# A change to a kernel

A Trainium2 kernel in raw Bass for eight cores. Each change is traced through the code before it is run; then its result is given, and at the end why.

## The inputs

From the reference program:

~~~python
kernel_name = 'mk_sandwich_d1_jaxref_4096_9d2f96'
def setup_inputs(seed: int = 0):
    np.random.seed(seed)
    _w = jnp.asarray
    def _L0_attn_setup():
        import jax, jax.numpy as jnp
        import numpy as np
        B, S, HID = (1, 2048, 4096)
        H, HK, D = (32, 8, 128)
        L = D // 4
        key = jax.random.key(seed)
        ks = jax.random.split(key, 7)
        s = 0.02
        return {'hidden_states': jax.random.normal(ks[0], (B, S, HID), jnp.float32), 'Wq': jax.random.normal(ks[1], (H * D, HID), jnp.float32) * s, 'Wk_down': jax.random.normal(ks[2], (HK * L, HID), jnp.float32) * s, 'Wv_down': jax.random.normal(ks[3], (HK * L, HID), jnp.float32) * s, 'Wk_up': jax.random.normal(ks[4], (HK * D, HK * L), jnp.float32) * s, 'Wv_up': jax.random.normal(ks[5], (HK * D, HK * L), jnp.float32) * s, 'Wo': jax.random.normal(ks[6], (HID, H * D), jnp.float32) * s}
    _L0_attn_in = _L0_attn_setup()
    def _L0_ffn_setup():
        import jax, jax.numpy as jnp
        import numpy as np
        N_EXPERTS = 28
        TOP_K = 2
        RANK = 8
        LORA_ALPHA = 16
        SCALING = LORA_ALPHA / RANK
        TEMP = 1.0
        key = jax.random.key(seed)
        ks = jax.random.split(key, 5)
        B, S, D_IN, D_OUT = (4, 2048, 4096, 4096)
        x = jax.random.normal(ks[0], (B, S, D_IN), dtype=jnp.float32)
        base_W = jax.random.normal(ks[1], (D_OUT, D_IN), dtype=jnp.float32) * (1.0 / np.sqrt(D_IN))
        gate_W = jax.random.normal(ks[2], (N_EXPERTS, D_IN), dtype=jnp.float32) * (1.0 / np.sqrt(D_IN))
        lora_A = jax.random.normal(ks[3], (N_EXPERTS, RANK, D_IN), dtype=jnp.float32) * (1.0 / np.sqrt(D_IN))
        lora_B = jax.random.normal(ks[4], (N_EXPERTS, D_OUT, RANK), dtype=jnp.float32) * 0.01
        return {'x': x, 'base_W': base_W, 'gate_W': gate_W, 'lora_A': lora_A, 'lora_B': lora_B}
    _L0_ffn_in = _L0_ffn_setup()
    _d = {
        "L0_attn_hidden_states": _L0_attn_in["hidden_states"],
        "L0_attn_Wq": _L0_attn_in["Wq"],
        "L0_attn_Wk_down": _L0_attn_in["Wk_down"],
        "L0_attn_Wv_down": _L0_attn_in["Wv_down"],
        "L0_attn_Wk_up": _L0_attn_in["Wk_up"],
        "L0_attn_Wv_up": _L0_attn_in["Wv_up"],
        "L0_attn_Wo": _L0_attn_in["Wo"],
        "L0_ffn_base_W": _L0_ffn_in["base_W"],
        "L0_ffn_gate_W": _L0_ffn_in["gate_W"],
        "L0_ffn_lora_A": _L0_ffn_in["lora_A"],
        "L0_ffn_lora_B": _L0_ffn_in["lora_B"],
    }
    _x0 = _d["L0_attn_hidden_states"]
    _d["L0_attn_hidden_states"] = jax.random.normal(jax.random.fold_in(jax.random.key(seed), 1), (2, 4096, 4096), dtype=_x0.dtype)
    del _x0
    return _d
~~~

## The kernel

This version passes the check below. Parts that the changes do not touch are left out, as marked.

~~~python
import math
import numpy as np
import concourse.bass as bass
import concourse.mybir as mybir
from concourse.bass_utils import run_bass_kernel_spmd
F32 = mybir.dt.float32
BF16 = mybir.dt.bfloat16
I32 = mybir.dt.int32
AF = mybir.ActivationFunctionType
AL = mybir.AluOpType
AX = mybir.AxisListType.X
SEQ = 4096
DM = 4096
EPS = 1e-5
SCALE = 1.0 / math.sqrt(128.0)
GSCALE = 2.0
NE = 28
KB = 1024
O_A = 16512
O_B = O_A + 64 * KB
O_C = O_B + 64 * KB
O_D = O_C + 32 * KB
O_E = O_D + 32 * KB
O_ONES, O_ID, O_B32, O_QRT, O_TRI, O_THR = O_E, O_E + 256, O_E + 512, O_E + 768, O_E + 832, O_E + 896
O_NCS = O_E + 928
O_SM = O_NCS + 160
O_BST = O_SM + 512
O_WS = O_BST + 384
O_R = O_WS + 1536
class T:
    pass
def tensors(nc):
    t = T()
    ein = lambda name, shape: nc.dram_tensor(name, shape, F32, kind="ExternalInput").ap()
# ... lines 35 to 46 left out
    t.OUT = nc.dram_tensor("OUT", [1024, DM], F32, kind="ExternalOutput").ap()
    t.RMD = nc.dram_tensor("RMD", [6, 2, 512], F32, kind="Internal").ap()
    internal = lambda name, shape, dt: nc.dram_tensor(name, shape, dt, kind="Internal").ap()
# ... lines 50 to 54 left out
    A = lambda name, shape, dt, off: nc.alloc_sbuf_tensor_at(name, shape, dt, offset=off)
# ... lines 56 to 107 left out
    t.PS = [nc.alloc_psum_tensor("ps%d" % i, [128, 1024], F32) for i in range(4)]
    S = nc.alloc_semaphore
# ... lines 110 to 147 left out
    t.w_ld = [S("w_ld%d" % i) for i in range(4)]
    t.w_mm = S("w_mm")
    t.y_mm, t.y_ev = S("y_mm"), S("y_ev")
    t.xa_ld = S("xa_ld")
# ... lines 152 to 162 left out
    t.outa_st = [S("outa_st0"), S("outa_st1")]
    t.outb_st = S("outb_st")
    return t
def bank(t, b):
    return t.PS[b // 2][:, (b % 2) * 512:(b % 2 + 1) * 512]
def bank16(t, b):
    return bank(t, b).bitcast(BF16)
class Piece:
    def __init__(self, kt, q0, off, strip):
        self.kt, self.q0, self.n, self.off, self.strip = kt, q0, 512 - q0, off, strip
def half_units(half):
    units = []
    if half == 1:
        for i in range(8):
            units.append([Piece(2 * i, 0, 0, False), Piece(2 * i + 1, 0, 512, False)])
    k0 = 16 * half
    banks = [[0]] + [[i, 16 - i] for i in range(1, 8)]
    for b in range(0, 8, 2):
        unit = []
        for j in range(2):
            off = j * 512
            for k in banks[b + j]:
                unit.append(Piece(k0 + k, 32 * k, off, True))
                off += 512 - 32 * k
        units.append(unit)
    units.append([Piece(k0 + 8, 256, 0, True)])
    return units
UNITS = half_units(0) + half_units(1)
NU = len(UNITS)
NU0 = 5
ZB = {6: (0, 4), 14: (5, 12), 17: (13, 17)}
NZ = len(ZB)
NSLOT = 3
NPR = 16
LAG = 5
MASKED = [any(p.strip for p in u) for u in UNITS]
NMASK = sum(MASKED)
def zbatch(n):
    h, u = divmod(n, NU)
    return h * NZ + sum(u > hi for lo, hi in ZB.values())
def masks_to(n):
    h, u = divmod(n, NU)
    return h * NMASK + sum(MASKED[:u + 1])
def z_plan(half):
    load, out, first = [0] * 4, [], [True] * 4
    units = UNITS[:NU0] if half == 0 else UNITS[NU0:]
    for unit in units:
        mine = []
        for p in unit:
            if half == 0 and p.kt == 0:
                for g in range(4):
                    mine.append([p, g, True, False])
                first = [False] * 4
                continue
            g = min(range(4), key=lambda x: (load[x], x))
            mine.append([p, g, first[g], False])
            load[g] += p.n
            first[g] = False
        out.append(mine)
    seen = [False] * 4
    for mine in reversed(out):
        for m in reversed(mine):
            if not seen[m[1]]:
                m[3] = seen[m[1]] = True
    return out
ZPLAN = z_plan(0) + z_plan(1)
def entries():
    out = []
    pre = [("V", 0, i) for i in range(8)]
    for g in range(8):
        items = []
        if g < 7:
            items += [("K", g + 1, i) for i in range(4)]
            p = g // 2 + 1
            if p < 4:
                items += [("V", p, (g % 2) * 4 + i) for i in range(4)]
        for uu in range(4 * NU):
            h, u = g * 4 + uu // NU, uu % NU
            out.append(("S", h, u))
            if h == 0 and u < 6:
                out += [pre.pop(0) for _ in range(2 if u < 2 else 1)]
            if u in (4, 8) and items and h > 0:
                out.append(items.pop(0))
        if g == 0:
            out += items
    return out
ENT = entries()
INDEX = {e: i for i, e in enumerate(ENT)}
S_NO = {}
for _e in ENT:
    if _e[0] == "S":
        S_NO[_e] = len(S_NO)
LATE = 3
def spreads():
    out = {}
    for h in range(32):
        out[INDEX["S", h, 6] + 2] = 2 * h
        out[INDEX["S", h, 17] + 2] = 2 * h + 1
    return out
SPREAD = spreads()
def half_steps():
    out = {}
    def put(j, *what):
        out.setdefault(j, []).append(what)
    for h in range(32):
        put(INDEX["S", h, 4] + 1, "o", h, 0)
        put(INDEX["S", h, 6] + LATE, "z", h, 0)
        put(INDEX["S", h, 17] + LATE, "o", h, 1)
        put(INDEX["S", h, 17] + LATE, "z", h, 1)
        e = INDEX["S", h, 6] + 2 + LATE
        put(e, "r", h, 0, 0)
        put(e + 1, "r", h, 0, 1)
        put(e + 2, "s", h, 0)
        e = INDEX["S", h, 17] + 2 + LATE
        put(e, "r", h, 1, 0)
        put(e + 2, "r", h, 1, 1)
        put(e + 3, "s", h, 1)
    return out
STEPS = half_steps()
def pass_of(stage, half, oc):
    return stage * 16 + half * 8 + oc
TRANS = {pass_of(st, 1 - st, 1 + k): (4 * st + k) for st in range(2) for k in range(4)}
LORA = {pass_of(0, 1, 5): 0, pass_of(1, 0, 5): 1}
def weight_stream():
    out, freed, used = [], [], 0
    for p in range(32):
        stage, oc = p // 16, p % 8
        for q in range(4):
            out.append(("WO" if stage == 0 else "BW", oc * 4 + q))
            if stage == 0 and q == 3:
                freed.append(("y_mm", 4 * (p + 1)))
            else:
                used += 1
                freed.append(("w_mm", used))
            if p in LORA and q == 0:
                out += [("AG", 0), ("AG", 1)]
                used += 1
                freed += [("w_mm", used), ("h_mm", LORA[p] + 1)]
    return out, freed
STREAM, FREED = weight_stream()
FIRST = {}
for _n, _e in enumerate(STREAM):
    if _e[0] != "AG":
        FIRST[(len(FIRST) // 4, len(FIRST) % 4)] = _n
RAW = 5
SUMS = list(range(RAW)) + [32, 33, 34, 35]
SUM_NO = {k: n for n, k in enumerate(SUMS)}
def gpsimd_program(nc, t):
    g = nc.gpsimd
    g.iota(t.IOTI[:, 0:32], pattern=[[4, 32]], base=0, channel_multiplier=-1)
    g.iota(t.IOTI[:, 32:160], pattern=[[1, 128]], base=0, channel_multiplier=-1)
    g.drain()
    g.tensor_copy(t.IOTF[:], t.IOTI[:])
    g.drain().then_inc(t.iota_rdy, 1)
    for qt in range(4):
        for hd in range(2):
            g.dma_start(out=t.WQ[hd][:, qt * 1024:(qt + 1) * 1024],
                        in_=t.WQ4[hd][:, qt * 1024:(qt + 1) * 1024]).then_inc(t.wqq_ld[qt * 2 + hd], 16)
        for k in range(4):
            p = qt * 4 + k
            g.dma_start(out=t.XT[:, p * 2048:(p + 1) * 2048], in_=t.XTO[p]).then_inc(t.xt_ld[p], 16)
    def wq_released(hd):
        if hd < RAW:
            g.wait_ge(t.cw_mm, SUM_NO[hd] + 1)
        g.wait_ge(t.qm_mm, hd + 1)
    for hd in range(2, 32):
        if hd >= 3:
            wq_released(hd - 3)
        g.dma_start(out=t.WQ[hd % 3][:], in_=t.WQ4[hd]).then_inc(t.wq_ld[hd % 3], 16)
        if 6 <= hd < 30:
            n = hd - 6
            g.wait_ge(t.sq_mm, 32)
            if n >= 2:
                g.wait_ge(t.tile_st, n - 1)
            g.dma_start(out=t.XS[n % 2][:], in_=t.XB[n]).then_inc(t.xs_ld[n % 2], 16)
        if 25 <= hd < 28:
            g.dma_start(out=t.WKV[hd - 25][:], in_=t.WKVD4[hd - 25]).then_inc(t.wkv_ld[hd - 25], 16)
    wq_released(29)
    g.dma_start(out=t.WKV[3][:], in_=t.WKVD4[3]).then_inc(t.wkv_ld[3], 16)
    for n in range(24):
        if n < 7:
            g.wait_ge(t.xo_mm, n + 1)
        else:
            m = n - 7
            if m % 4 < 3:
                g.wait_ge(t.xr_mm, (m // 4) * 3 + m % 4 + 1)
            else:
                g.wait_ge(t.kv_mm, 8 + 4 * (m // 4 + 1))
        g.dma_start(out=t.XR[n % 7][:], in_=t.XTB[n]).then_inc(t.xr_ld[n % 7], 16)
        if n == 6:
            g.wait_ge(t.kv_mm, 8)
            g.dma_start(out=t.WUP[:], in_=t.WKUV[:]).then_inc(t.wup_ld, 16)
    for n in range(32):
        g.dma_start(out=t.WOC[n], in_=t.WO[n]).then_inc(t.woc_st[n // 4], 16)
    for tile in range(8):
        g.dma_start(out=t.XOC[tile], in_=t.XOWN[tile * 128:(tile + 1) * 128, :]).then_inc(t.xoc_st, 16)
    for k in range(2):
        g.dma_start(out=t.AGC[k], in_=t.AG[k]).then_inc(t.agc_st, 16)
    for oc in range(8):
        g.dma_start(out=t.BMC[oc], in_=t.BM[oc]).then_inc(t.bmc_st, 16)
    for n in range(32):
        g.dma_start(out=t.BWC[n], in_=t.BW[n]).then_inc(t.bwc_st[n // 4], 16)
    g.wait_ge(t.xoc_st, 128)
    g.wait_ge(t.z_mm, 32 * NZ)
    def residual(tile):
        if tile > 0:
            g.wait_ge(t.x1_rdy, tile)
        g.dma_start(out=t.XRA[:], in_=t.XOC[tile]).then_inc(t.xa_ld, 16)
    def reload(tile):
        if tile < 2:
            g.wait_ge(t.x1_rdy, 8)
        else:
            g.wait_ge(t.out_rdy, 2 * (tile - 1))
        g.wait_ge(t.x1_st[tile], 16)
        g.dma_start(out=t.X1R[tile % 2][:], in_=t.X1D[tile]).then_inc(t.x1_ld[tile % 2], 16)
    def store(tile):
        for hf in range(2):
            g.wait_ge(t.out_rdy, 2 * tile + hf + 1)
            g.dma_start(out=t.OUT[tile * 128:(tile + 1) * 128, hf * 2048:(hf + 1) * 2048],
                        in_=t.OSTA[hf][:]).then_inc(t.outa_st[hf], 16)
    residual(0)
    for tile in range(4):
        residual(tile + 1)
        g.wait_ge(t.x1_rdy, tile + 1)
        g.dma_start(out=t.X1D[tile], in_=t.Y[tile][:]).then_inc(t.x1_st[tile], 16)
    for tile in range(5, 8):
        residual(tile)
    reload(0)
    reload(1)
    for tile in range(4):
        store(tile)
        if tile < 2:
            reload(tile + 2)
    for hf in range(2):
        g.wait_ge(t.outa_st[hf], 64)
def tensor_program(nc, t):
    pe = nc.tensor
    def chunk_sums(k, b):
        w = t.WQ[k % 3] if k < 32 else t.WKV[k - 32]
        for m in range(8):
            grp = m % 4
            mm = pe.matmul(bank(t, b)[grp * 32:(grp + 1) * 32, :], t.ONES[:, 0:32],
                           w[:, m * 512:(m + 1) * 512], start=(m < 4), stop=(m >= 4))
        mm.then_inc(t.cw_mm, 1)
    def column_sum(k, out):
        n = SUM_NO[k]
        pe.wait_ge(t.ws_rdy, n + 1)
        ws = t.WSH[:, (n % 2) * 256:(n % 2 + 1) * 256]
        pe.matmul(out, ws[:, 0:128], t.B32[:, 0:1], start=True, stop=False)
        pe.matmul(out, ws[:, 128:256], t.B32[:, 0:1], start=False, stop=True).then_inc(t.cs_mm, 1)
    def squares(c):
        pe.wait_ge(t.sq_rdy, c + 1)
        for e in range(2):
            mm = pe.matmul(bank(t, 6 + e), t.ONES[:], t.SQ[c % 4][:, e * 512:(e + 1) * 512],
                           start=(c == 0), stop=(c == 31))
        mm.then_inc(t.sq_mm, 1)
    pe.wait_ge(t.const_rdy, 1)
    for c in range(32):
        if c % 8 == 0:
            pe.wait_ge(t.wqq_ld[c // 8 * 2], 16)
            pe.wait_ge(t.wqq_ld[c // 8 * 2 + 1], 16)
        if c % 2 == 0:
            pe.wait_ge(t.xt_ld[c // 2], 16)
        for hd in range(2):
            for e in range(2):
                mm = pe.matmul(bank(t, 2 * hd + e), t.WQ[hd][:, c * 128:(c + 1) * 128],
                               t.XT[:, c * 1024 + e * 512:c * 1024 + (e + 1) * 512],
                               start=(c == 0), stop=(c == 31))
            if c == 31:
                mm.then_inc(t.qm_mm, 1)
        for e in range(2):
            mm = pe.matmul(bank(t, 4 + e), t.ONES[:],
                           t.XT[:, c * 1024 + e * 512:c * 1024 + (e + 1) * 512],
                           start=(c == 0), stop=(c == 31))
        if c == 31:
            mm.then_inc(t.own_mm, 1)
        if c > 0:
            squares(c - 1)
    squares(31)
    def q_product(hd, c, e):
        b0 = (4, 0, 2)[(hd - 2) % 3]
        return pe.matmul(bank(t, b0 + e), t.WQ[hd % 3][:, c * 128:(c + 1) * 128],
                         t.XT[:, c * 1024 + e * 512:c * 1024 + (e + 1) * 512],
                         start=(c == 0), stop=(c == 31))
    def q_ready(hd):
        pe.wait_ge(t.wq_ld[hd % 3], 16 * (hd // 3 + (1 if hd % 3 == 2 else 0)))
    pe.wait_ge(t.mean_rd, 1)
    q_ready(2)
    for c in range(32):
        for e in range(2):
            mm = q_product(2, c, e)
        if c == 31:
            mm.then_inc(t.qm_mm, 1)
        if c == 7:
            pe.wait_ge(t.var_rd, 1)
            chunk_sums(0, 6)
            chunk_sums(1, 7)
        if c == 23:
            column_sum(0, bank(t, 6)[:, 0:1])
            column_sum(1, bank(t, 7)[:, 0:1])
    pe.wait_ge(t.q_ev, 1)
    chunk_sums(2, 6)
    pe.wait_ge(t.q_ev, 2)
    q_ready(3)
    q_ready(4)
    for c in range(32):
        for hd in (3, 4):
            for e in range(2):
                mm = q_product(hd, c, e)
            if c == 31:
                mm.then_inc(t.qm_mm, 1)
            elif hd == 4:
                mm.then_inc(t.xt_mm, 1)
        if c == 7:
            column_sum(2, bank(t, 6)[:, 0:1])
            chunk_sums(3, 7)
        if c == 28:
            column_sum(3, bank(t, 7)[:, 0:1])
    pe.wait_ge(t.q_ev, 3)
    chunk_sums(4, 6)
    for half in range(2):
        for hd in (5, 6):
            if half == 0:
                pe.wait_ge(t.q_ev, hd - 2)
                q_ready(hd)
            for c in range(half * 16, half * 16 + 16):
                if hd == 5:
                    pe.wait_ge(t.xc_rdy, c + 1)
                for e in range(2):
                    mm = q_product(hd, c, e)
                if c == 31:
                    mm.then_inc(t.qm_mm, 1)
        if half == 0:
            column_sum(4, bank(t, 6)[:, 0:1])
    for hd in range(7, 32):
        pe.wait_ge(t.q_ev, hd - 2)
        q_ready(hd)
        for c in range(32):
            for e in range(2):
                mm = q_product(hd, c, e)
            if c == 31:
                mm.then_inc(t.qm_mm, 1)
            if hd >= 28 and c == 15:
                column_sum(hd + 4, bank(t, 6 + hd % 2)[:, 0:1])
        if 27 <= hd < 31:
            cg = hd - 27
            if cg >= 2:
                pe.wait_ge(t.ncs_rd, cg - 1)
            pe.wait_ge(t.wkv_ld[cg], 16)
            chunk_sums(32 + cg, 6 + cg % 2)
    def own_down(c, e, cg):
        mm = pe.matmul(bank(t, e * 4 + cg), t.WKV[cg][:, c * 128:(c + 1) * 128],
                       t.XT[:, c * 1024 + e * 512:c * 1024 + (e + 1) * 512],
                       start=(c == 0), stop=(c == 31))
        if c == 31:
            mm.then_inc(t.kv_mm, 1)
        return mm
    pe.wait_ge(t.q_ev, 31)
    for c in range(8):
        for e in range(2):
            for cg in range(2):
                own_down(c, e, cg)
    pe.wait_ge(t.q_ev, 33)
    pe.wait_ge(t.ncs_rd, 4)
    for c in range(8):
        for e in range(2):
            for cg in range(2, 4):
                mm = own_down(c, e, cg)
        if c % 4 == 3:
            mm.then_inc(t.xo_mm, 1)
    for c in range(8, 24):
        for e in range(2):
            for cg in range(4):
                mm = own_down(c, e, cg)
        if c % 4 == 3:
            mm.then_inc(t.xo_mm, 1)
    for e in range(2):
        for c in range(24, 32):
            for cg in range(4):
                mm = own_down(c, e, cg)
            if e == 1 and c == 27:
                mm.then_inc(t.xo_mm, 1)
    def k_item(a, b, ps):
        for j2 in range(2):
            for pair in range(2):
                kc = ((2 * b + j2) * 4 + pair) * 512
                mm = pe.matmul(ps[:, j2 * 512:(j2 + 1) * 512],
                               t.WUP[:, pair * 1024 + a * 128:pair * 1024 + (a + 1) * 128],
                               t.KCV[:, kc:kc + 512], start=(pair == 0), stop=(pair == 1))
        mm.then_inc(t.k_mm, 1)
    for i in range(6):
        for c in range(32):
            n = i * 4 + c // 8
            if c % 8 == 0:
                pe.wait_ge(t.xr_ld[n % 7], 16 * (n // 7 + 1))
            for cg in range(4):
                if c == 0:
                    pe.wait_ge(t.kv_ev, i * 4 + cg + 1)
                mm = pe.matmul(bank(t, (i % 2) * 4 + cg), t.WKV[cg][:, c * 128:(c + 1) * 128],
                               t.XR[n % 7][:, (c % 8) * 512:(c % 8 + 1) * 512],
                               start=(c == 0), stop=(c == 31))
                if c == 31:
                    mm.then_inc(t.kv_mm, 1)
            if c % 8 == 7 and c < 31:
                mm.then_inc(t.xr_mm, 1)
            if i == 5 and c in (15, 19, 23, 27):
                b = (c - 15) // 4
                if b == 0:
                    pe.wait_ge(t.wup_ld, 16)
                    pe.wait_ge(t.kv_ev, 28)
                if b >= 2:
                    pe.wait_ge(t.ka_ev, b - 1)
                k_item(0, b, t.PS[b % 2])
    def k_ready(a, n):
        pe.wait_ge(t.ka_ev, a * 4 + n)
    def v_ready(p, n):
        if p == 0:
            pe.wait_ge(t.va_ev, min(n, 4))
            if n > 4:
                pe.wait_ge(t.vd_ev, n - 4)
        else:
            pe.wait_ge(t.va_ev, 4 + (p - 1) * 8 + n)
    def slot_free(j):
        if j < 2:
            pe.wait_ge(t.ka_ev, 3 + j)
            return
# ... lines 589 to 662 left out
    def spread(m):
        pe.wait_ge(t.z_cp, m + 1)
        pe.matmul(bank(t, 7), t.B32[:], t.ZS[m % 2][:], start=True, stop=True).then_inc(t.n_mm, 1)
# ... lines 666 to 673 left out
    def wload(n):
        pe.wait_ge(t.w_ld[n % 4], 16 * (n // 4 + 1))
    def transposes(tile, b0):
        pe.wait_ge(t.x1_rdy, tile + 1)
        for k in range(4):
            for c8 in range(8):
                c = k * 8 + c8
                tp = pe.transpose(bank16(t, b0 + k)[:, c8 * 128:(c8 + 1) * 128],
                                  t.Y[tile][:, c * 128:(c + 1) * 128], t.IDENT[:])
            tp.then_inc(t.tp_mm, 1)
    def lora_rows(half, n, b0):
        pe.wait_ge(t.tpa_ev, 8 * half + 8)
        pe.wait_ge(t.tpv_ev, 8 * half + 8)
        for k in range(2):
# ... lines 688 to 694 left out
            if k == 0:
                mm.then_inc(t.w_mm, 1)
        mm.then_inc(t.h_mm, 1)
    def gated_rows(half, b0):
        pe.wait_ge(t.hs_rdy, half * 4 + 4)
        for tt in range(4):
            pe.transpose(bank16(t, b0)[:, 512 + tt * 128:512 + (tt + 1) * 128],
                         t.HS[tt][:, 0:128], t.IDENT[:])
            tp = pe.transpose(bank16(t, b0 + 1)[0:96, 512 + tt * 128:512 + (tt + 1) * 128],
                              t.HS[tt][:, 128:224], t.IDENT[:])
        tp.then_inc(t.hst_mm, 1)
# ... lines 706 to 721 left out
    def others_evicted(p):
        if p <= 16:
            pe.wait_ge(t.y_ev, 4 * p)
        else:
            pe.wait_ge(t.f_ev, 4 * (p - 16))
    def product(p, c, tt):
        half = p // 8 % 2
        q = (half * 32 + c) * 512 + tt * 128
        return pe.matmul(bank(t, p % 2 * 4 + tt), t.Q[:, q:q + 128],
                         t.W[FIRST[p, c // 8] % 4][:, (c % 8) * 512:(c % 8 + 1) * 512],
                         start=(c == 0), stop=(c == 31 and p < 16))
    def lora_out(p, tt):
        half, b = p // 8 % 2, (p - 16) % 2
        if tt == 0:
            pe.wait_ge(t.bm_ld[b], 16 * ((p - 16) // 2 + 1))
        q = half * 512 + tt * 128
        pe.matmul(bank(t, p % 2 * 4 + tt), t.HST[:, q:q + 128], t.BMS[b][:, 0:512], start=False, stop=False)
        pe.matmul(bank(t, p % 2 * 4 + tt), t.HST[0:96, 1024 + q:1024 + q + 128], t.BMS[b][0:96, 512:1024],
                  start=False, stop=True).then_inc(t.f_mm, 1)
    for p in range(31):
        other = (1 - p % 2) * 4
        for c in range(32):
# ... lines 744 to 755 left out
            if c % 8 == 7 and (c < 31 or p >= 16):
                mm.then_inc(t.w_mm, 1)
            if p in TRANS and c == 8:
                others_evicted(p)
# ... lines 760 to 821 left out
    def q_banks(hd):
        b0 = hd * 2 if hd < 2 else (4, 0, 2)[(hd - 2) % 3]
        v.wait_ge(t.qm_mm, hd + 1)
        return [bank(t, b0 + e) for e in range(2)]
# ... lines 826 to 840 left out
    def q_evict(hd):
        ps = q_banks(hd)
        for e in range(2):
            op = v.tensor_tensor(qv[:, :, hd, :, e], ps[e].rearrange("p (h i) -> p h i", h=2, i=256),
                                 t.ROWN[:, e * 512:(e + 1) * 512].rearrange("p (h i) -> p h i", h=2, i=256),
                                 AL.mult)
        op.then_inc(t.q_ev, 1)
    def centre(c):
        if c < 31:
            v.wait_ge(t.xt_mm, c + 1)
        else:
            v.wait_ge(t.qm_mm, RAW)
        x = t.XT[:, c * 1024:(c + 1) * 1024]
        v.tensor_tensor(x, x, t.MROWN[:], AL.subtract).then_inc(t.xc_rdy, 1)
# ... lines 855 to 868 left out
    def tile_factors(i):
        sm = t.SM[:, i * 20:(i + 1) * 20]
        mean = sm[:, 0:8].rearrange("p (t k) -> p t k", t=4, k=2)[:, :, 0]
        v.wait_ge(t.sd4_rdy, i + 1)
        v.reciprocal(sm[:, 12:16], sm[:, 8:12])
        v.drain()
        v.tensor_tensor(sm[:, 16:20], mean, sm[:, 12:16], AL.mult)
        v.drain().then_inc(t.rm_rdy, 1)
# ... lines 877 to 953 left out
    def item_evict(j, kind, a, b):
        if kind == "V" and a == 0 and b >= 4:
            v.wait_ge(t.v_mm, b + 1)
            v.tensor_copy(t.VF[0][:, b * 1024:(b + 1) * 1024], t.PS[j % NSLOT][:, 0:1024]).then_inc(t.vd_ev, 1)
# ... lines 958 to 989 left out
    def y_statistics(p):
        half, oc = p // 8, p % 8
        for tt in range(4):
            tile = half * 4 + tt
            v.wait_ge(t.y_ev, p * 4 + tt + 1)
            v.bn_stats(t.BSTY[:, tile * 48 + oc * 6:tile * 48 + oc * 6 + 6],
                       t.Y[tile][:, oc * 512:(oc + 1) * 512])
    def f_statistics(p, tt):
        half, oc = p // 8 % 2, p % 8
        tile = half * 4 + tt
        v.wait_ge(t.f_ev, (p - 16) * 4 + tt + 1)
        v.bn_stats(t.BSTY[:, tile * 48 + oc * 6:tile * 48 + oc * 6 + 6],
                   t.F[tile][:, oc * 512:(oc + 1) * 512])
    def group(no):
        return t.SM[:, (no % 5) * 24:(no % 5) * 24 + 24]
    def aggregate(no, tiles):
        sm = group(no)
        v.drain()
        for k, tile in enumerate(tiles):
            v.bn_aggr(sm[:, k * 2:k * 2 + 2], t.BSTY[:, tile * 48:(tile + 1) * 48])
        v.drain()
        n = len(tiles)
        return sm, sm[:, 0:2 * n].rearrange("p (t k) -> p t k", t=n, k=2)[:, :, 1]
    def shift(no, n):
        sm = group(no)
        v.wait_ge(t.ls_rdy, no + 1)
        v.reciprocal(sm[:, 16:16 + n], sm[:, 12:12 + n])
        v.drain()
        mean = sm[:, 0:2 * n].rearrange("p (t k) -> p t k", t=n, k=2)[:, :, 0]
        v.scalar_tensor_tensor(sm[:, 20:20 + n], mean, -1.0, sm[:, 16:16 + n], AL.mult, AL.mult)
        v.drain()
        return sm[:, 20:20 + n]
    def y_norm_factors(no, half):
        sm, var = aggregate(no, range(half * 4, half * 4 + 4))
        v.tensor_single_scalar(sm[:, 8:12], var, EPS, AL.add).then_inc(t.lv_rdy, 1)
        bias = shift(no, 4)
        if half == 0:
            v.wait_ge(t.mx_ld, 32)
        v.tensor_tensor(bias, bias, t.MX8[:, half * 4:half * 4 + 4], AL.subtract).then_inc(t.lr_rdy, 1)
    def add_residual(tile):
        v.wait_ge(t.yn_rdy, tile + 1)
        v.wait_ge(t.xa_ld, 16 * (tile + 1))
        for hf in range(2):
            cols = slice(hf * 2048, (hf + 1) * 2048)
            op = v.tensor_tensor(t.Y[tile][:, cols], t.Y[tile][:, cols], t.XRA[:, cols], AL.add)
        op.then_inc(t.x1_rdy, 1)
# ... lines 1036 to 1048 left out
    def x1_scale(no, half):
        v.wait_ge(t.ls_rdy, no + 1)
        v.reciprocal(t.R8[:, half * 4:half * 4 + 4], group(no)[:, 12:16])
    def ut_evict(tile, b0):
        half, tt = tile // 4, tile % 4
        ut = t.Q[:].rearrange("p (h c q) -> p h c q", h=2, c=32, q=512)
        for k in (1, 3):
            v.wait_ge(t.tp_mm, tile * 4 + k + 1)
            v.tensor_copy(ut[:, half, k * 8:(k + 1) * 8, tt * 128:(tt + 1) * 128],
                          bank16(t, b0 + k).rearrange("p (c q) -> p c q", c=8, q=128)).then_inc(t.tpv_ev, 1)
# ... lines 1059 to 1096 left out
    def inside(p):
        other = (1 - p % 2) * 4
        if p in TRANS:
            ut_evict(TRANS[p], other)
            if TRANS[p] % 4 == 0:
                x1_scale(1 + 2 * (p // 16), p // 16)
        if p in LORA:
            gate(LORA[p], other)
    def f_norm_factors(no, tiles):
        sm, var = aggregate(no, tiles)
        n = len(tiles)
        v.tensor_tensor(sm[:, 8:8 + n], var, t.VE8[:, tiles[0]:tiles[0] + n], AL.add).then_inc(t.lv_rdy, 1)
    def f_norm_shift(no, tiles):
        bias = shift(no, len(tiles))
        v.tensor_tensor(bias, bias, t.MX8[:, tiles[0]:tiles[0] + len(tiles)], AL.add).then_inc(t.lr_rdy, 1)
# ... lines 1112 to 1200 left out
    def y_evict(p):
        half, oc = p // 8, p % 8
        for tt in range(4):
            s.wait_ge(t.y_mm, p * 4 + tt + 1)
            s.activation(t.Y[half * 4 + tt][:, oc * 512:(oc + 1) * 512], bank(t, p % 2 * 4 + tt),
                         AF.Identity).then_inc(t.y_ev, 1)
    def f_evict(p, tt):
        half, oc = p // 8 % 2, p % 8
        tile = half * 4 + tt
        s.wait_ge(t.f_mm, (p - 16) * 4 + tt + 1)
        if p == 16:
            s.wait_ge(t.x1_st[tile], 16)
        s.activation(t.F[tile][:, oc * 512:(oc + 1) * 512], bank(t, p % 2 * 4 + tt), AF.Identity
                     ).then_inc(t.f_ev, 1)
    def group(no):
        return t.SM[:, (no % 5) * 24:(no % 5) * 24 + 24]
    def sd(no, n):
        sm = group(no)
        s.wait_ge(t.lv_rdy, no + 1)
        s.activation(sm[:, 12:12 + n], sm[:, 8:8 + n], AF.Sqrt).then_inc(t.ls_rdy, 1)
    def y_norm(no, tile):
        sm, k = group(no), tile % 4
        s.wait_ge(t.lr_rdy, 1 + tile // 4)
        s.activation(t.Y[tile][:], t.Y[tile][:], AF.Identity, bias=sm[:, 20 + k:21 + k],
                     scale=sm[:, 16 + k:17 + k]).then_inc(t.yn_rdy, 1)
    def f_norm(no, tile):
        sm, k = group(no), tile % 4 if tile < 4 else 0
        s.wait_ge(t.lr_rdy, 3 if tile < 4 else tile)
        for hf in range(2):
            cols = slice(hf * 2048, (hf + 1) * 2048)
            s.activation(t.F[tile][:, cols], t.F[tile][:, cols], AF.Identity, bias=sm[:, 20 + k:21 + k],
                         scale=sm[:, 16 + k:17 + k]).then_inc(t.fn_rdy, 1)
    def ut_evict(tile, b0):
        half, tt = tile // 4, tile % 4
        ut = t.Q[:].rearrange("p (h c q) -> p h c q", h=2, c=32, q=512)
        for k in (0, 2):
            s.wait_ge(t.tp_mm, tile * 4 + k + 1)
            s.activation(ut[:, half, k * 8:(k + 1) * 8, tt * 128:(tt + 1) * 128],
                         bank16(t, b0 + k).rearrange("p (c q) -> p c q", c=8, q=128), AF.Identity
                         ).then_inc(t.tpa_ev, 1)
    def inside(p):
        other = (1 - p % 2) * 4
        if p in TRANS:
            ut_evict(TRANS[p], other)
            if TRANS[p] % 4 == 0:
                sd(1 + 2 * (p // 16), 4)
        if p in LORA:
            s.wait_ge(t.gx_rdy, LORA[p] + 1)
            s.activation(t.EX[:], t.EX[:], AF.Exp).then_inc(t.ge_rdy, 1)
# ... lines 1250 to 1274 left out
def sync_program(nc, t):
# ... lines 1276 to 1294 left out
    def freed(n):
        kind, count = FREED[n]
        if kind == "y_mm":
            sp.wait_ge(t.y_mm, count)
        elif kind == "h_mm":
            sp.wait_ge(t.h_mm, count)
        else:
            sp.wait_ge(t.w_mm, count)
    def lora_b(k):
        if k == 0:
            sp.wait_ge(t.bmc_st, 128)
            sp.wait_ge(t.on_rdy, 64)
        if k >= 2:
            sp.wait_ge(t.f_mm, 4 * (k - 1))
        sp.dma_start(out=t.BMS[k % 2][:], in_=t.BMC[k % 8]).then_inc(t.bm_ld[k % 2], 16)
# ... lines 1310 to 1334 left out
def build(nc):
    t = tensors(nc)
    gpsimd_program(nc, t)
    tensor_program(nc, t)
    vector_program(nc, t)
    scalar_program(nc, t)
    sync_program(nc, t)
def _weights(inputs):
# ... lines 1343 to 1346 left out
    C = np.ascontiguousarray
# ... lines 1348 to 1352 left out
    AG = C(ag.reshape(2, 16, 128, 252).transpose(0, 2, 1, 3).reshape(2, 128, 16 * 252))
    bm = np.zeros((256, DM), np.float32)
    bm[0:224, :] = lB.transpose(1, 0, 2).reshape(DM, 224).T
    BM = C(bm.reshape(2, 128, 8, 512).transpose(2, 1, 0, 3).reshape(8, 128, 1024))
    return dict(WKVD4=WKVD4, WQ4=WQ4, WO=moving(Wo), BW=moving(bW), AG=AG, BM=BM)
def _up_weights(inputs, j):
    out = []
    for k in ("L0_attn_Wk_up", "L0_attn_Wv_up"):
        w = np.asarray(inputs[k], np.float32).T.reshape(4, 64, 1024)
        w = w[[(j + u) % 4 for u in range(4)]]
        out.append(w.reshape(2, 128, 1024))
    return np.ascontiguousarray(np.stack(out).transpose(2, 0, 1, 3).reshape(128, 4096))
def _tokens(xb, j):
    C = np.ascontiguousarray
# ... lines 1367 to 1394 left out
~~~

## The check

Each version is built for the chip and then run in the instruction-level simulator with its race detector on. The run must end, and the outputs must be finite and agree with the reference within bounds. A version can fail by a data race, a semaphore race, a deadlock, NaN or inf, wrong values, a read of memory that it has not written, or a refusal by the build. The simulator fills memory that was never written with NaN and refuses most reads of bytes that still belong to an earlier tile.

## Change 1, to the kernel above

~~~diff
--- before.py
+++ after.py
@@ -360,8 +360,10 @@
         g.dma_start(out=t.AGC[k], in_=t.AG[k]).then_inc(t.agc_st, 16)
     for oc in range(8):
         g.dma_start(out=t.BMC[oc], in_=t.BM[oc]).then_inc(t.bmc_st, 16)
-    for n in range(32):
+    def copy_bw(n):
         g.dma_start(out=t.BWC[n], in_=t.BW[n]).then_inc(t.bwc_st[n // 4], 16)
+    for n in range(16):
+        copy_bw(n)
     g.wait_ge(t.xoc_st, 128)
     g.wait_ge(t.z_mm, 32 * NZ)
     def residual(tile):
@@ -381,10 +383,16 @@
             g.dma_start(out=t.OUT[tile * 128:(tile + 1) * 128, hf * 2048:(hf + 1) * 2048],
                         in_=t.OSTA[hf][:]).then_inc(t.outa_st[hf], 16)
     residual(0)
+    for n in range(16, 24):
+        g.wait_ge(t.w_mm, 4 * (n - 16) + 1)
+        copy_bw(n)
     for tile in range(4):
         residual(tile + 1)
         g.wait_ge(t.x1_rdy, tile + 1)
         g.dma_start(out=t.X1D[tile], in_=t.Y[tile][:]).then_inc(t.x1_st[tile], 16)
+    for n in range(24, 32):
+        g.wait_ge(t.w_mm, 4 * (n - 16) + 1)
+        copy_bw(n)
     for tile in range(5, 8):
         residual(tile)
     reload(0)
~~~

### Trace

1. The diff, hunk by hunk.
 - Hunk 1: `copy_bw(n)` wraps the copy of `t.BW[n]` into `t.BWC[n]` that increments `bwc_st[n // 4]`. Only n = 0..15 stay in the old place.
 - Hunk 2a: after `residual(0)`, n = 16..23, each behind a wait on `w_mm` at `4 * (n - 16) + 1` (1, 5, ..., 29).
 - Hunk 2b: after the tile 0..3 loop and before `residual(5)`, n = 24..31 behind `w_mm` at 33, 37, ..., 61.

2. Hunk 1, data. The destinations `t.BWC[n]` and the increments are the old ones. `bwc_st[0..3]` reach 64 from n = 0..15, and `bwc_st[4..7]` still receive four copies each. Slots, bytes and shapes are the same. The waits of the sync queue on `bwc_st` are left out. Nothing moves to another buffer, so the question left is order.

3. What `w_mm` is worth at each pass. The tensor queue increments under `c % 8 == 7 and (c < 31 or p >= 16)`: three per pass for p < 16, four for p = 16 to 30. `LORA` is pass_of(0,1,5) = 13 and pass_of(1,0,5) = 21; `lora_rows` adds one each, under `if k == 0`. `weight_stream` counts the same way with `used`.
 - After pass 8: 27. Pass 9 gives 28, 29, 30 at c = 7, 15, 23.
 - After pass 15: 48 + 1 = 49.
 - Pass 16: 50..53. Pass 17: 54..57. Pass 18: 58 at c = 7, 59 at 15, 60 at 23, 61 at 31.

4. Hunk 2a: can `w_mm` reach 29 while gpsimd has issued only `residual(0)`? `TRANS` maps pass_of(0,1,1+k) to tile k: passes 9, 10, 11, 12 to tiles 0..3. Reaching 29 means passing c = 8 of pass 9, where tile 0's transposes wait for `x1_rdy >= 1`. `add_residual(0)` needs `yn_rdy >= 1` and `xa_ld >= 16`; the latter comes from `residual(0)`, placed ahead of the loop. Tile 1 is wanted only in pass 10, after 29 has been counted. The passes up to 9 use WO weights, whose copies come earlier on the gpsimd queue. This loop drains, and the tile loop then issues `residual(1)` onward.

5. The tile 0..3 loop. It issues `residual(1)` to `residual(4)`, each behind `x1_rdy >= tile`, and stores X1D for tiles 0..3. Pass 10 needs `x1_rdy >= 2`, which `residual(1)` supplies without a further `w_mm` wait. At its end gpsimd has seen `x1_rdy >= 4`, and `xa_ld` will reach 80 after `residual(4)`. No cycle here.

6. Hunk 2b, first trips. n = 24 waits for 33, n = 27 for 45, n = 28 for 49: all inside stage 0, where the tensor queue wants nothing beyond tile 3. n = 29 waits for 53 (end of pass 16), n = 30 for 57 (end of pass 17). `TRANS` has pass_of(1,0,1+k) = 17, 18, 19, 20 for tiles 4..7. Pass 17 needs `x1_rdy >= 5`, thus `xa_ld >= 80`, which `residual(4)` provides. `f_evict` at p = 16 waits on `x1_st[tile]` for tiles 0..3, already issued. So 57 is reachable.

7. Hunk 2b, last trip: n = 31 waits for `w_mm >= 61`, the end of pass 18. What does pass 18 need? `TRANS[18]` is tile 5. At c = 8 the tensor queue enters the `p in TRANS and c == 8` block, calling `others_evicted(p)`; the transposes' call line lies in the part left out directly after it, but the bank guard is here and `transposes` opens with `pe.wait_ge(t.x1_rdy, tile + 1)`, so 6. At that point `w_mm` is 58.
 - `x1_rdy` reaches 6 only from `add_residual(5)`, which waits for `xa_ld >= 16 * 6 = 96`.
 - The sixth `xa_ld` increment comes from `residual(5)`, in `for tile in range(5, 8)`, after the wait for 61 on the same gpsimd queue.
 - 61 comes from matmul c = 31 of pass 18, behind the wait for `x1_rdy >= 6`.
 Thus gpsimd waits for tensor, tensor for vector, and vector for gpsimd. A transposes call anywhere before c = 31 of that pass closes the same ring.

8. Is there another source of `xa_ld` or `x1_rdy`? In the printed lines `residual` alone increments `xa_ld`, and `add_residual` alone increments `x1_rdy`. Both queues obey program order at a wait, so timing cannot free it.

9. BWC supply to stage 1: block 7 (n = 28..31) is first used in pass 23, block 6 in pass 22; the last copy, n = 31, comes too late only because of the stall in step 7. No write-after-write race arises, since each DRAM block is written once.

10. Forecast: the first gated loop is harmless, but the second holds `residual(5)` behind a count that pass 18 can give only after tile 5's residual. The stop is certain on every schedule, so the kernel should hang before output is complete.

Verdict before the run: it deadlocks (chance of passing: 4 in 100).

### Result

The version deadlocked.

~~~text
DeadlockException: Deadlock detected!
simulate(): machine quiescent with 5 timeline(s) still parked — deadlock:
  Core 0: DVE waits for PL, PL waits for PE, PE waits for DVE.
  Core 0: DVE is stuck at I-19742 (EventSemaphore, just before kernel.py:1042): xa_ld (Sem218) is 80 and must be >= 96. PL I-491 (DMACopy, kernel.py:372) would add 16, but comes 3 instructions after I-488, where PL is stuck; 2 more instructions would add to it.
  Core 0: PL is stuck at I-488 (EventSemaphore, just before kernel.py:364): w_mm (Sem215) is 57 and must be >= 61. PE I-14660 (Matmult, kernel.py:738) would add 1, but comes 41 instructions after I-14619, where PE is stuck; 52 more instructions would add to it.
  Core 0: PE is stuck at I-14619 (EventSemaphore, just before kernel.py:738): tpv_ev (Sem231) is 8 and must be >= 10. DVE I-19799 (TensorCopy, kernel.py:1065) would add 1, but comes 57 instructions after I-19742, where DVE is stuck; 7 more instructions would add to it.
  Core 0: ACT is stuck at I-22230 (EventSemaphore, just before kernel.py:1228): lv_rdy (Sem219) is 3 and must be >= 4. DVE I-19788 (Drain, just before kernel.py:1056) would add 1, but comes 46 instructions after I-19742, where DVE is stuck; 5 more instructions would add to it.
  Core 0: SP is stuck at I-22675 (EventSemaphore, just before kernel.py:1331): w_mm (Sem215) is 57 and must be >= 58. PE I-14660 (Matmult, kernel.py:738) would add 1, but comes 41 instructions after I-14619, where PE is stuck; 52 more instructions would add to it.
~~~

## Trying a fix

Step 7 found the ring: I-488 is n = 31's wait for 61, holding `residual(5)`, so xa_ld stays 80. PE stops earlier, on tpv_ev 10. The DVE work ahead of that eviction likely covers tiles 5 to 7; all three residual loads must precede the gated copies.

~~~diff
--- before.py
+++ after.py
@@ -391,9 +391,9 @@
         g.wait_ge(t.x1_rdy, tile + 1)
         g.dma_start(out=t.X1D[tile], in_=t.Y[tile][:]).then_inc(t.x1_st[tile], 16)
+    for tile in range(5, 8):
+        residual(tile)
     for n in range(24, 32):
         g.wait_ge(t.w_mm, 4 * (n - 16) + 1)
         copy_bw(n)
-    for tile in range(5, 8):
-        residual(tile)
     reload(0)
     reload(1)
~~~

xa_ld can now reach 128 without any count above 29 in w_mm, so tile 4's eviction and pass 18 can proceed to 61. Copies 24 to 31 first serve passes 22 and 23, while `residual(7)` needs only x1_rdy 7, due before pass 19's transposes. `reload(0)` stays behind copies that need only 61. The main risk is a left-out sync wait on bwc_st[6] or bwc_st[7] placed earlier than weight order suggests. Chance of passing: 91 in 100.

The patched version passed the check.

The run confirms that with `residual(5)` to `residual(7)` ahead of the second gated loop the ring is gone; it was not run on a chip. The fault is cured, with more order than needed: copies 24 to 28 lose their early start.

- "must precede the gated copies" is too strong: n = 30's wait for 57 passed. The tiles 5 to 7 reading guesses at left-out lines.
- "without any count above 29": that is the largest gpsimd wait ahead; `x1_rdy >= 5` follows pass 15, at 49.

## Why change 1 failed

The deciding rule is the code's: each queue stops at its wait, and this ring has no other source. Before the change, all 32 BWC copies were issued without a `w_mm` wait, so no residual load stood behind a `w_mm` count. The Trainium skill page on debugging hangs names an unsatisfiable set of semaphore waits as a cause, so a chip would hang too.

The trace in hindsight. Step 7 decided it, and the counts of steps 5 and 6 hold as well.

Step 7's tensor edge is not where the run stopped. "At that point `w_mm` is 58" fits c = 8, but PE parked earlier, with `w_mm` at 57, on `tpv_ev`. The actual link is the vector queue's order, with `add_residual(5)` ahead of eviction increments PE needs. The lines that set this order, and PE's `tpv_ev` wait, are left out. The `x1_rdy >= 6` ring would close as well; it was not run.

Step 4's harmless first loop is confirmed: the failing run got past it, and the patched version keeps it and passed.

To carry over. When a copy is put on a queue behind a progress count, find the instruction that gives that count. Then check, for each such wait, that nothing needed to reach that instruction comes later on the same queue as the wait, following the other engines' in-order queues too.
